# A change to a kernel

A Trainium2 kernel in raw Bass. Each change is traced through the code before it is run; then its result is given, and at the end why.

## The inputs

From the reference program:

~~~python
kernel_name = 'mk_adaln_d1_jaxref_r8_ed8d82'
~~~

The reference program's inputs, by name, type and shape:

~~~text
L0_attn_x: float32 [1, 1024, 256]
L0_attn_Wq: float32 [256, 256]
L0_attn_bq: float32 [256]
L0_attn_Wk: float32 [256, 256]
L0_attn_bk: float32 [256]
L0_attn_Wv: float32 [256, 256]
L0_attn_bv: float32 [256]
L0_attn_Wo: float32 [256, 256]
L0_attn_bo: float32 [256]
L0_attn_slopes: float32 [16]
L0_ffn_router_w: float32 [16, 256]
L0_ffn_expert_bias: float32 [16]
L0_ffn_gate_proj: float32 [16, 256, 224]
L0_ffn_up_proj: float32 [16, 256, 224]
L0_ffn_down_proj: float32 [16, 224, 256]
L0_c: float32 [1, 256]
L0_wmod: float32 [256, 1536]
~~~

## The kernel

This version passes the check below. Parts that the changes do not touch are left out, as marked.

~~~python
from contextlib import ExitStack
import numpy as np
import concourse.bass as bass
from concourse import mybir
F32 = mybir.dt.float32
BF16 = mybir.dt.bfloat16
U32 = mybir.dt.uint32
I32 = mybir.dt.int32
ALU = mybir.AluOpType
ACT = mybir.ActivationFunctionType
AX_X = mybir.AxisListType.X
P = 128
T = 1024
NT = T // P
E = 256
KE = E // P
H = 16
D = E // H
VW = D + 1
CH = 512
NCH = T // CH
TC = CH // P
LN_EPS = 1e-5
GATE_MIN = 0.25
HT = P // D
Q_PARTS = (0, 1, 2, 0, 1, 0)
K_PARTS = (0, 0, 0, 1, 1, 2)
R_QK = 6 * D
R_AL = 6 * TC
R_M = 3
R_ALL = R_QK + R_AL + R_M
W_DIST = T + (NT - 1) * P
DIST0 = (NT - 1) * P
SLOTS = 4
NX = 16
TOPK = 4
INTER = 224
IH = INTER // 2
NTAB = 48
MAX_TILES = (T * TOPK + NX * (P - 1)) // P
def host_constants():
    def bf16_bits(a):
        return (np.ascontiguousarray(a, np.float32).view(np.uint32) >> 16).astype(np.uint16)
    i = np.arange(P)[:, None]
    dist = -np.abs(i - (np.arange(W_DIST)[None, :] - DIST0)).astype(np.float32)
    c = (np.arange(P) % NT)[:, None]
    j = np.arange(T)[None, :]
    same = (j // P) == c
    alibi_key = np.where(same, 0, -np.abs(j - P * c)).astype(np.float32)
    alibi_sign = np.sign(np.arange(NT)[None, :] - c).astype(np.float32)
    t = np.arange(T)
    rows = [((t // P) % TC == k) * 1.0 for k in range(TC)]
    qrows = np.stack(rows * 3 + [r * (t % P) for r in rows] * 3)
    merge = np.zeros((P, NCH * VW), np.float32)
    for g in range(4):
        for d in range(VW):
            merge[32 * g + d, (g % NCH) * VW + d] = 1.0
    return {
        "ident": np.eye(P, dtype=np.float32),
        "dist": dist,
        "alibi_key": alibi_key,
        "alibi_sign": alibi_sign,
        "query_rows": bf16_bits(qrows),
        "one_rows": bf16_bits(np.ones((R_M, T))),
        "triangle": bf16_bits(np.concatenate([np.triu(np.ones((P, P)), 1), np.ones((P, P))], 1)),
        "route": np.concatenate([merge] + [np.broadcast_to(r, (P, r.shape[-1])) for r in (
            np.arange(NX), P * np.arange(NT), np.arange(NTAB), np.arange(P),
            1 + T * np.arange(TOPK)[None, None, :] + P * np.arange(NT)[None, :, None] + np.arange(P)[:, None, None])
            for r in [np.asarray(r).reshape(-1 if np.ndim(r) == 1 else P, *([] if np.ndim(r) == 1 else [-1]))]],
            1).astype(np.float32),
    }
def on_partitions(ap, n):
    return bass.AP(ap.tensor, ap.offset, [[0, n]] + [list(a) for a in ap.ap])
def adaln_block(nc, a, out):
    with ExitStack() as ctx:
        def sb(name, shape, dt=F32):
            return ctx.enter_context(nc.sbuf_tensor(name, shape, dt))
        def sem(name):
            return ctx.enter_context(nc.semaphore(name))
        def dram(name, shape, dt):
            return nc.dram_tensor(name, shape, dt, kind="Internal").ap()
        q_rows = dram("q_rows", [6, H * D, T], BF16)
        k_rows = dram("k_rows", [6, H * D, T], BF16)
# ... lines 84 to 90 left out
        flat_dn = w_dn[:].rearrange("p x k n -> p (x k n)")
        def carver(flat):
            used = [0]
            def carve(shape, dt=F32):
                n = int(np.prod(shape[1:])) * (1 if dt in (F32, U32, I32) else 2) // (1 if dt in (F32, U32, I32) else 4)
                v = flat[0:shape[0], used[0]:used[0] + n]
                used[0] += n
                assert used[0] <= flat.shape[1]
                v = v if dt == F32 else v.bitcast(dt)
                names = "abcdef"[:len(shape) - 1]
                return v.rearrange(f"p ({' '.join(names)}) -> p {' '.join(names)}",
                                   **{c: m for c, m in zip(names[1:], shape[2:])}) if len(shape) > 2 else v
            return carve
# ... lines 104 to 120 left out
        cond = sb("cond", [P, KE])
        cond_silu = sb("cond_silu", [P, KE])
        cond_bc = sb("cond_bc", [P, KE, P])
        modc = sb("modc", [P, 4, KE])
        gates = sb("gates", [P, 2, E])
        qk_bias = sb("qk_bias", [P, 2, KE])
        q_bias_s = sb("q_bias_s", [P, KE])
        v_bias = sb("v_bias", [P, E])
        o_bias = sb("o_bias", [P, E])
        x_bias = sb("x_bias", [P, NX])
        rwT = sb("rwT", [P, KE, NX])
        slopes = sb("slopes", [P, H])
        slope_hc = sb("slope_hc", [P, 1])
        ident = sb("ident", [P, P])
        triangle = sb("triangle", [P, 2, P], BF16)
        route = sb("route", [P, NCH * VW + NX + NT + NTAB + P + NT * TOPK])
        merge = route[:, 0:NCH * VW]
        dist = sb("dist", [P, W_DIST])
        table_call = sb("table_call", [1, 1])
        stats = sb("stats", [P, NT, 6])
        mv = sb("mv", [P, NT, 2])
        std = sb("std", [P, NT])
        rstd = sb("rstd", [P, NT])
        al_sign = sb("al_sign", [P, NT])
        sign_part = sb("sign_part", [P, 3, NT], BF16)
        v_all = sb("v_all", [P, NT, E])
        q_st = sb("q_st", [P, SLOTS, T], BF16)
        k_st = sb("k_st", [P, NCH, SLOTS, T], BF16)
        v_st = sb("v_st", [P, 2, NT, 32])
        bias_t = sb("bias_t", [P, 2, W_DIST])
        bias_d = sb("bias_d", [P, SLOTS, P])
        slope_now = sb("slope_now", [P, 2, 1])
        junk = sb("junk", [P, 2, CH], BF16)
        mx = sb("mx", [P, 2, NT, NCH])
        negm = sb("negm", [P, 2, NT])
        m_rest = sb("m_rest", [P, NT])
        m_part = sb("m_part", [P, 2, R_M, NT], BF16)
        m_row = sb("m_row", [R_M * NT, P], BF16)
        ident_b = sb("ident_b", [P, P], BF16)
        probs = sb("probs", [P, 4, T])
        o_sb = sb("o_sb", [P, CH])
        rsum = sb("rsum", [P, TC, NCH])
        attn = sb("attn", [P, NCH, TC, E])
        al_rest = attn[:].rearrange("p c t e -> p (c t e)")[:, 0:T]
        xn = v_all
        late = carver(bias_t[:].rearrange("p s n -> p (s n)"))
        attT = late([P, 2, KE, P])
        logits = late([P, NT, NX])
# ... lines 169 to 173 left out
        top_s = late([P, NT])
        hot = late([P, NT, TOPK, NX])
        hot_a = late([P, NT, TOPK, NX])
        mask = late([P, NT, NX], BF16)
        before = late([P, NT, NX])
        over = late([P, NX, NT])
        n_tiles = late([P, NX])
        ends = late([P, NX])
        starts = late([P, NX])
        pos = late([P, NT, TOPK])
        pos_i = late([P, NT, TOPK], I32)
        lo_i = late([P, NT, TOPK], I32)
        hi_i = late([P, NT, TOPK], I32)
        lo_f = late([P, NT, TOPK])
        hi_f = late([P, NT, TOPK])
        hot_lo = late([P, 2, P])
        hot_hi = late([P, 2, NTAB])
        tab_f = late([P, NTAB])
        tab_e = late([P, NTAB])
        tab_i = late([P, NTAB, 2], I32)
        exp_f = late([1, NTAB])
        exp_i = late([1, NTAB], I32)
        late = carver(probs[:].rearrange("p s n -> p (s n)"))
        xg = late([P, 4, E])
        xT = late([P, 2, KE, P])
        silu = late([P, 2, INTER])
        hid = late([P, 2, INTER])
        hidT = late([P, 2, 2, P])
        y_sb = late([P, 4, E])
        idx = late([P, 4, 2], I32)
        idx_s = late([P, 4, 1], I32)
        ended = xg.rearrange("p s e -> p (s e)")[0:1, 0:NTAB * NX]
        z_sb = [k_st[:, s // 2].rearrange("p s n -> p (s n)").bitcast(F32)[:, (s % 2) * 1024:(s % 2) * 1024 + 1024]
                for s in range(4)] + [q_st[:].rearrange("p s n -> p (s n)").bitcast(F32)[:, s * 1024:s * 1024 + 1024]
                                      for s in range(2)]
        z_sb = [z.rearrange("p (j e) -> p j e", j=TOPK) for z in z_sb]
        ps = ctx.enter_context(nc.psum_tensor("ps", [P, 8, CH], F32))
        ps_max = [ps[:, 0, :], ps[:, 1, :]]
        ps_st = [ps[:, 2:4, :], ps[:, 4:6, :]]
        ps_o = ps[:, 6, :]
        ps_misc = ps[:, 7, :]
        ps_ot = ps_misc[:, 0:TC * NCH * VW].rearrange("p (t c d) -> p t c d", t=TC, c=NCH)
        x_in = [sem("x_in0"), sem("x_in1")]
        cond_in = sem("cond_in")
        wmod_in = [sem("wmod_in0"), sem("wmod_in1")]
        w_in = [sem(f"w_in{w}") for w in range(4)]
        ident_in = sem("ident_in")
# ... lines 221 to 236 left out
        dve_chain = sem("dve_chain")
# ... lines 238 to 282 left out
        attT_evac = sem("attT_evac")
        y1_ready = sem("y1_ready")
        x2_done = sem("x2_done")
        var2_done = sem("var2_done")
        std2_done = sem("std2_done")
        xn_done = sem("xn_done")
        xn_stored = sem("xn_stored")
        xnT_ready = sem("xnT_ready")
        xnT_evac = sem("xnT_evac")
        logits_ready = sem("logits_ready")
        top_shift = sem("top_shift")
        top_exp = sem("top_exp")
        mask_done = sem("mask_done")
        before_ready = sem("before_ready")
        hot_done = sem("hot_done")
        hot_used = sem("hot_used")
        tab_done = sem("tab_done")
        idx_cp = sem("idx_cp")
        idx_s_cp = sem("idx_s_cp")
        gathered = [sem(f"gathered{s}") for s in range(4)]
        xgT_ready = sem("xgT_ready")
        xT_act = sem("xT_act")
        xT_dve = sem("xT_dve")
        gu_ready = sem("gu_ready")
        silu2_done = sem("silu2_done")
        hid_done = sem("hid_done")
        hidT_ready = sem("hidT_ready")
        hidT_evac = sem("hidT_evac")
        y_ready = sem("y_ready")
        y_evac = sem("y_evac")
        scattered = [sem(f"scattered{s}") for s in range(4)]
# ... lines 314 to 319 left out
        N_GROUPS = 23
        emptied_by = (["dve"] * 3 + ["act", "dve"] * 2 + ["act"] * 16)
        bank_of = [0, 1, 2, 3, 4, 5, 6, 7, 2, 3, 4, 5, 6, 2, 3, 4, 5, 6, 2, 3, 4, 5, 6]
        def count(group, engine):
            return sum(e == engine for e in emptied_by[:group + 1])
        def wait_emptied(eng, group):
            s = dve_evac if emptied_by[group] == "dve" else act_evac
            eng.wait_ge(s, count(group, emptied_by[group]))
        def settle(eng):
            eng.sem_inc(settled, 1)
        def at(i, c, per=SLOTS, k=1):
            return k * (4 * i + c)
        def is0(i):
            return isinstance(i, int) and i == 0
        def steps(eng, step):
            for c in (-2, -1, 0):
                step(0, c)
            with eng.Fori(0, 3) as i:
                for c in range(1, 1 + SLOTS):
                    step(i, c)
            for c in (1, 2, 3):
                step(3, c)
        def tiles(eng, tile, first, last):
            for k in range(first, 8):
                tile(0, k)
            with eng.Fori(2, MAX_TILES // 4) as i:
                for c in range(4):
                    tile(i, c)
            for k in range(MAX_TILES // 4 * 4, last):
                tile(MAX_TILES // 4, k - MAX_TILES // 4 * 4)
        def kind(i, c):
            if isinstance(i, int):
                h = 4 * i + c
                return h + 2 < H, 0 <= h + 1 < H, h >= 0, h >= 1
            return True, True, True, True
        @block.sync
        def _(sp):
            wm = a["wmod"].rearrange("(k p) m -> p k m", p=P)
            for k in range(2):
                sp.dma_start(x_sb[:, 4 * k:4 * k + 4, :],
                             a["x"].rearrange("(t p) e -> p t e", p=P)[:, 4 * k:4 * k + 4, :]).then_inc(x_in[k], 16)
            sp.dma_start(ident[:], a["ident"]).then_inc(ident_in, 16)
            def load_w(n):
                w = a[("Wq", "Wk", "Wv", "Wo")[n]]
                sp.dma_start(w_raw[:, n], w.rearrange("(k p) e -> p k e", p=P)).then_inc(w_in[n], 16)
# ... lines 365 to 371 left out
            sp.dma_start(rw_raw, a["router_w"]).then_inc(router_in, 16)
            sp.dma_start(q_st[R_QK:R_QK + R_AL], a["query_rows"].bitcast(BF16).unsqueeze(1).broadcast_to([R_AL, SLOTS, T])).then_inc(rows_in, 16)
            sp.dma_start(k_st[R_QK + R_AL:R_ALL].rearrange("p c s n -> p (c s) n"),
                         a["one_rows"].bitcast(BF16).unsqueeze(1).broadcast_to([R_M, NCH * SLOTS, T])).then_inc(rows_in, 16)
            def store_qk(n):
                f, first, last = ((0, 0, 2), (0, 2, HT), (1, 0, HT))[n]
                p0, p1 = D * first, D * last
                for w, rows in enumerate((q_rows, k_rows)):
                    sp.wait_ge(qk_split, 4 * f + 2 * w + 2)
                    g = 0
                    for k in (3, 2, 1):
                        src = (qk_part[p0:p1, w, f, 0:k, :] if w == 0 else
                               qk_part[p0:p1, w, f, 3 - k:4 - k, :].broadcast_to([p1 - p0, k, T]))
                        sp.dma_start(rows[g:g + k, P * f + p0:P * f + p1, :].rearrange("g r t -> r g t"),
                                     src).then_inc(qk_stored[n], 16)
                        g += k
            def load_qk(i, c):
                s, h = c % SLOTS, at(i, c)
                sp.dma_start(q_st[0:R_QK, s, :], q_rows[:, bass.ds(h * D, D), :]).then_inc(st_in[s], 16)
                for ch in range(NCH):
                    sp.dma_start(k_st[0:R_QK, ch, s, :], k_rows[:, bass.ds(h * D, D), :]).then_inc(st_in[s], 16)
            def load_al(i, c):
                s, h = c % SLOTS, at(i, c)
                for ch in range(NCH):
                    sp.dma_start(k_st[R_QK:R_QK + R_AL, ch, s, :], al_rows[:, bass.ds(h * NT + ch * TC, TC), :]).then_inc(al_ld[s], 16)
# ... lines 397 to 459 left out
            def evac_qk(n, g, w, f, ch):
                act.wait_ge(pe_group, g + 1)
                if n >= 2:
                    act.wait_ge(qk_rest, n - 1)
                bias = q_bias_s[:, f:f + 1] if w == 0 else qk_bias[:, 1, f:f + 1]
                act.activation(qk_f[:, n % 2], ps[:, bank_of[g], :], ACT.Identity, bias=bias,
                               scale=D ** -0.5 if w == 0 else 1.0).then_inc(act_evac, 1)
                act.wait_ge(act_evac, count(g, "act"))
                act.copy(qk_part[:, w, f, 0, CH * ch:CH * ch + CH], qk_f[:, n % 2]).then_inc(qk_first, 1)
            def second_part(n, w, f, ch):
                act.wait_ge(qk_rest, n + 1)
                act.copy(qk_part[:, w, f, 1, CH * ch:CH * ch + CH], qk_r[:, n % 2]).then_inc(qk_second, 1)
            def make_bias_t(i, c, third):
                if not (isinstance(i, int) and 4 * i + c < 2):
                    act.wait_ge(max_used, at(i, c - 1, k=16))
                settle(act)
                w = W_DIST // 3
                act.activation(bias_t[:, c % 2, w * third:w * third + w], dist[:, w * third:w * third + w], ACT.Identity,
                               scale=slopes[:, bass.ds(at(i, c), 1)]).then_inc(bias_t_done if third < 2 else bias_a_done, 1)
# ... lines 479 to 522 left out
            def evac_o(i, c):
                act.wait_ge(pv_done, at(i, c, k=4) + 4)
                if not (is0(i) and c == 0):
                    act.wait_ge(ot_ready, at(i, c) + 1)
                act.copy(o_sb[:], ps_o).then_inc(o_evac, 1)
            def evac_rows(i, g):
                act.wait_ge(mT_ready, at(i, g) + 1)
                if not (is0(i) and g == 0):
                    act.wait_ge(m_stored, at(i, g, k=16))
                act.copy(m_row[:], ps_misc[0:R_M * NT, 256:256 + P]).then_inc(m_evac, 1)
# ... lines 533 to 570 left out
        def _(pool):
# ... lines 572 to 579 left out
            pool.dma_start(triangle[:].rearrange("p a b -> p (a b)"), a["triangle"].bitcast(BF16)).then_inc(late_in, 16)
            pool.dma_start(route[:], a["route"]).then_inc(late_in, 16)
            pool.memset(v_st[:], 0.0).then_inc(v_init, 1)
            pool.wait_ge(v_init, 1)
            pool.memset(v_st[:, :, :, D:D + 1], 1.0).then_inc(v_init, 1)
            def take_slope(i, c):
                if not (isinstance(i, int) and 4 * i + c < 2):
                    pool.wait_ge(bias_d_done, at(i, c) - 1)
                pool.tensor_copy(slope_now[:, c % 2, :], slopes[:, bass.ds(at(i, c), 1)]).then_inc(slope_cp, 1)
                pool.wait_ge(slope_cp, at(i, c) + 1)
            def make_bias_p(i, c):
                s = c % 2
                w = 2 * W_DIST // 3
                pool.wait_ge(max_used, at(i, c - 1, k=16))
                settle(pool)
                pool.tensor_scalar(bias_t[:, s, w:], dist[:, w:], slope_now[:, s, :], None, ALU.mult).then_inc(bias_p_done, 1)
            def make_bias_d(i, c):
                s = c % 2
                if not isinstance(i, int) or 4 * i + c >= SLOTS:
                    pool.wait_ge(st_ready, at(i, c - 3, k=NT))
                settle(pool)
                pool.tensor_scalar(bias_d[:, c % SLOTS, :], dist[:, DIST0:DIST0 + P], slope_now[:, s, :], None,
                                   ALU.mult).then_inc(bias_d_done, 1)
            def stage_v(i, c):
                if not isinstance(i, int) or 4 * i + c >= 2:
                    pool.wait_ge(pv_done, at(i, c - 1, k=4))
                pool.tensor_copy(v_st[:, c % 2, :, 0:D], v_all[:, :, bass.ds(at(i, c, k=D), D)]).then_inc(v_staged, 1)
            chain = [0]
            def link(ins):
                chain[0] += 1
                ins.then_inc(pool_chain, 1)
                pool.wait_ge(pool_chain, chain[0])
# ... lines 612 to 616 left out
            def third_part(n, w, f, ch):
                pool.wait_ge(qk_second, n + 1)
                pool.tensor_tensor(qk_part[:, w, f, 2, CH * ch:CH * ch + CH], qk_r[:, n % 2],
                                   qk_part[:, w, f, 1, CH * ch:CH * ch + CH], ALU.subtract).then_inc(qk_split, 1)
            def rest_of(n, w, f, ch):
                pool.wait_ge(qk_first, n + 1)
                pool.wait_ge(qk_split, n - 1)
                pool.tensor_tensor(qk_r[:, n % 2], qk_f[:, n % 2], qk_part[:, w, f, 0, CH * ch:CH * ch + CH],
                                   ALU.subtract).then_inc(qk_rest, 1)
# ... lines 626 to 649 left out
            pool.wait_ge(raw_mod, 1)
            pool.tensor_scalar(modc[:, 3, :], modc[:, 3, :], 1.0, None, ALU.add).then_inc(raw_mod, 1)
            pool.wait_ge(act_evac, count(GATE, "act"))
            link(pool.tensor_scalar(gsign[:], gates[:], 0.0, 2.0, ALU.is_ge, ALU.mult))
# ... lines 654 to 657 left out
            pool.wait_ge(act_evac, count(WO, "act"))
            pool.tensor_tensor(wo_sb[:], wT[:, 3], gates[:, 0:1, :].broadcast_to([P, KE, E]), ALU.mult).then_inc(wo_done, 1)
            link(pool.tensor_tensor(o_bias[:], o_bias[:], gates[:, 0, :], ALU.mult))
            pool.wait_ge(xh_done, NT)
            pool.tensor_tensor(x_sb[:], x_sb[:], o_bias[:].unsqueeze(1).broadcast_to([P, NT, E]), ALU.add).then_inc(xg_done, 1)
            def load_expert(i, c):
                n = at(i, c)
                for half, name in enumerate(("gate_proj", "up_proj")):
                    pool.dma_start(w_gu[:, bass.ds(n, 1), :, INTER * half:INTER * half + INTER],
                                   a[name][bass.ds(n, 1)].rearrange("x (k p) n -> p x k n", p=P)).then_inc(w_done, 16)
                pool.dma_start(w_dn[0:IH, bass.ds(n, 1), :, :],
                               a["down_proj"][bass.ds(n, 1)].rearrange("x (k p) n -> p x k n", p=IH)).then_inc(w_done, 16)
# ... lines 670 to 689 left out
            def tile(i, c):
                k = 4 * i + c if isinstance(i, int) else None
                if k is None or 0 <= k + 3 < MAX_TILES:
# ... lines 693 to 696 left out
                    settle(pool)
                    pool.tensor_copy(idx[:, s, :].unsqueeze(1), tab_i[:, bass.ds(at(i, c + 3), 1), :]).then_inc(idx_cp, 1)
                    pool.wait_ge(idx_cp, at(i, c + 3) + 1)
                    settle(pool)
# ... lines 701 to 703 left out
                if k is None or 0 <= k - 3 < MAX_TILES:
                    s = (c - 3) % 4
                    pool.wait_ge(y_evac, at(i, c - 3) + 1)
                    settle(pool)
                    pool.tensor_copy(idx_s[:, s, :].unsqueeze(1), tab_i[:, bass.ds(at(i, c - 3), 1), 1:2]).then_inc(idx_s_cp, 1)
                    pool.wait_ge(idx_s_cp, at(i, c - 3) + 1)
                    settle(pool)
# ... lines 711 to 715 left out
        def _(dve):
# ... lines 717 to 719 left out
            def link(ins):
                chain[0] += 1
                ins.then_inc(dve_chain, 1)
                dve.wait_ge(dve_chain, chain[0])
# ... lines 724 to 730 left out
            link(last)
            dve.tensor_scalar(std[:], mv[:, :, 1], LN_EPS, None, ALU.add).then_inc(var_done, 1)
            dve.wait_ge(std_done, 1)
            link(dve.reciprocal(rstd[:], std[:]))
            for t in range(NT):
                dve.tensor_scalar(xh[:, t, :], x_sb[:, t, :], mv[:, t, 0:1], rstd[:, t:t + 1],
                                  ALU.subtract, ALU.mult).then_inc(xh_done, 1)
            for w in range(2):
                dve.wait_ge(pe_group, WQ + w + 1)
# ... lines 740 to 746 left out
            dve.tensor_copy(al_part[:, 3:6, :].rearrange("p g (j n) -> p g j n", n=P),
                            sign_part[:].unsqueeze(3).broadcast_to([P, 3, NT, P])).then_inc(sign_done, 1)
            dve.wait_ge(pe_group, MODA + 1)
            dve.tensor_copy(modc[:, 0:2, :].rearrange("p m k -> p (m k)"), ps[:, bank_of[MODA], 0:2 * KE]).then_inc(dve_evac, 1)
            dve.wait_ge(dve_evac, MODA + 1)
            dve.tensor_scalar(modc[:, 1, :], modc[:, 1, :], 1.0, None, ALU.add).then_inc(mod_done, 1)
            dve.wait_ge(mod_done, 1)
            for ch in range(NCH):
                g = XT + KE * ch + 1
                dve.wait_ge(pe_group, g + 1)
                dve.tensor_scalar(hT[:, 1, CH * ch:CH * ch + CH], ps[:, bank_of[g], :], modc[:, 1, 1:2], modc[:, 0, 1:2],
                                  ALU.mult, ALU.add).then_inc(dve_evac, 1)
            dve.tensor_copy(cond_bc[:], cond_silu[:].unsqueeze(2).broadcast_to([P, KE, P])).then_inc(bc_done, 1)
            dve.tensor_copy(ident_b[:], ident[:])
            dve.wait_ge(consts_in, 16 * 4)
            dve.tensor_scalar(q_bias_s[:], qk_bias[:, 0, :], D ** -0.5, None, ALU.mult).then_inc(q_bias_done, 1)
            for n in range(4):
                w, ch = n // 2, n % 2
# ... lines 765 to 771 left out
            def step(i, c):
                maxima, rows, _, output = kind(i, c)
                g = c + 2
                for q in range(NT):
                    if maxima:
# ... lines 777 to 782 left out
                        for half in range(NCH):
# ... lines 784 to 787 left out
                            dve.tensor_tensor_reduce(
                                junk[:, half, :], ps_max[half], bias_t[:, g % 2, off:off + CH], 1.0, -3.0e38,
                                ALU.add, ALU.max, mx[:, g % 2, q, half:half + 1]).then_inc(max_used, 1)
                            if rows and n == 0:
                                total_max(i, c + 1)
# ... lines 793 to 800 left out
            def total_max(i, g):
                dve.wait_ge(max_used, at(i, g, k=16) + 16)
                dve.tensor_reduce(negm[:, g % 2, :], mx[:, g % 2], AX_X, ALU.max, negate=True).then_inc(negm_done, 1)
            def split_rows(i, g, n):
                full, rest, part = negm[:, g % 2, :], m_rest[:], m_part[:, g % 2]
                if n == 0:
                    dve.wait_ge(negm_done, at(i, g) + 1)
                    settle(dve)
                else:
                    dve.wait_ge(m_chain, at(i, g, k=4) + n)
                (dve.tensor_copy(part[:, 0, :], full) if n == 0 else
                 dve.tensor_tensor(rest, full, part[:, 0, :], ALU.subtract) if n == 1 else
                 dve.tensor_copy(part[:, 1, :], rest) if n == 2 else
                 dve.tensor_tensor(part[:, 2, :], rest, part[:, 1, :], ALU.subtract)).then_inc(m_chain, 1)
            def normalise(i, c):
                dve.wait_ge(ot_ready, at(i, c) + 2)
                if not (is0(i) and c == 0):
                    dve.wait_ge(ot_used, at(i, c) + 1)
                dve.reciprocal(rsum[:], ps_ot[:, :, :, D]).then_inc(ot_recip, 1)
                dve.wait_ge(ot_recip, at(i, c) + 1)
                dve.tensor_tensor(attn[:, :, :, bass.ds(at(i, c, k=D), D)].rearrange("p c t d -> p t c d"),
                                  ps_ot[:, :, :, 0:D], rsum[:].unsqueeze(3).broadcast_to([P, TC, NCH, D]),
                                  ALU.mult).then_inc(ot_used, 1)
            steps(dve, step)
            normalise(3, 3)
            for t in range(NT):
                hf = t // TC
                dve.wait_ge(y1_ready, t + 1)
                dve.wait_ge(xg_done, 1)
                dve.tensor_tensor(x_sb[:, t, :], ps[:, 2 + t % 2, 0:E], x_sb[:, t, :], ALU.add).then_inc(x2_done, 1)
                dve.wait_ge(x2_done, t + 1)
                last = dve.bn_stats(stats[:, t, :], x_sb[:, t, :])
                if t % TC == TC - 1:
# ... lines 834 to 837 left out
                    dve.tensor_scalar(std[:, TC * hf:TC * hf + TC], mv[:, TC * hf:TC * hf + TC, 1], LN_EPS, None,
                                      ALU.add).then_inc(var2_done, 1)
                    dve.wait_ge(std2_done, hf + 1)
                    link(dve.reciprocal(rstd[:, TC * hf:TC * hf + TC], std[:, TC * hf:TC * hf + TC]))
                    for n in range(TC * hf, TC * hf + TC):
                        dve.tensor_scalar(xn[:, n, :], x_sb[:, n, :], mv[:, n, 0:1], rstd[:, n:n + 1],
                                          ALU.subtract, ALU.mult).then_inc(xn_done, 1)
            dve.wait_ge(late_in, 16 * 3)
            for hf in range(NCH):
                dve.wait_ge(logits_ready, hf + 1)
                link(dve.tensor_tensor(logits[:, TC * hf:TC * hf + TC, :],
                                       ps[:, hf, 0:TC * NX].rearrange("p (t x) -> p t x", t=TC),
                                       x_bias[:].unsqueeze(1).broadcast_to([P, TC, NX]), ALU.add))
                for t in range(TC * hf, TC * hf + TC):
                    last = dve.max(top8[:, t, :], logits[:, t, :])
                link(last)
                for t in range(TC * hf, TC * hf + TC):
                    last = dve.max_index(top8_i[:, t, :], top8[:, t, :], logits[:, t, :])
            link(last)
            col = [NCH * VW]
            def consts(n):
                col[0] += n
                return route[:, col[0] - n:col[0]]
            c_experts, c_sizes, c_tiles, c_slots, c_rows = (consts(n) for n in (NX, NT, NTAB, P, NT * TOPK))
            link(dve.tensor_copy(top_i, top8_i[:, :, 0:TOPK]))
            link(dve.tensor_tensor(hot, top_i.unsqueeze(3).broadcast_to([P, NT, TOPK, NX]),
                                   c_experts.unsqueeze(1).unsqueeze(1).broadcast_to([P, NT, TOPK, NX]), ALU.is_equal))
            link(dve.tensor_reduce(before, hot.rearrange("p t j x -> p t x j"), AX_X, ALU.add))
            dve.tensor_copy(mask, before).then_inc(mask_done, 1)
            dve.tensor_tensor(top_w, top8[:, :, 0:TOPK], top8[:, :, 0:1].broadcast_to([P, NT, TOPK]),
                              ALU.subtract).then_inc(top_shift, 1)
            dve.wait_ge(top_exp, 1)
            link(dve.tensor_reduce(top_s, top_e, AX_X, ALU.add))
            link(dve.reciprocal(top_s, top_s))
            dve.tensor_tensor(top_w, top_e, top_s.unsqueeze(2).broadcast_to([P, NT, TOPK]), ALU.mult)
            dve.wait_ge(before_ready, 1)
            counts = ps[:, 3, 0:NX]
            link(dve.tensor_tensor(over, counts.unsqueeze(2).broadcast_to([P, NX, NT]),
                                   c_sizes.unsqueeze(1).broadcast_to([P, NX, NT]), ALU.is_gt))
            link(dve.tensor_reduce(n_tiles, over, AX_X, ALU.add))
            dve.memset(starts, 1.0)
            link(dve.tensor_copy(before, ps[:, 2, 0:P].rearrange("p (t x) -> p t x", t=NT)))
            link(dve.tensor_tensor_scan(ends, starts, n_tiles, 0.0, ALU.mult, ALU.add))
            link(dve.tensor_tensor(starts, ends, n_tiles, ALU.subtract))
            link(dve.tensor_scalar(starts, starts, float(P), None, ALU.mult))
            link(dve.tensor_tensor(before, before, starts.unsqueeze(1).broadcast_to([P, NT, NX]), ALU.add))
            link(dve.tensor_tensor(hot_a, hot, before.unsqueeze(2).broadcast_to([P, NT, TOPK, NX]), ALU.mult))
            link(dve.tensor_reduce(pos, hot_a, AX_X, ALU.add))
            link(dve.tensor_copy(pos_i, pos))
            dve.tensor_scalar(hi_i, pos_i, 7, None, ALU.logical_shift_right)
            link(dve.tensor_scalar(lo_i, pos_i, P - 1, None, ALU.bitwise_and))
            dve.tensor_copy(hi_f, hi_i)
            link(dve.tensor_copy(lo_f, lo_i))
            for n in range(NT * TOPK):
                t, j = n // TOPK, n % TOPK
                if n >= 2:
                    dve.wait_ge(hot_used, n - 1)
                dve.tensor_scalar(hot_lo[:, n % 2, :], c_slots, lo_f[:, t, j:j + 1], None, ALU.is_equal).then_inc(hot_done, 1)
                dve.tensor_scalar(hot_hi[:, n % 2, :], c_tiles, hi_f[:, t, j:j + 1], c_rows[:, n:n + 1],
                                  ALU.is_equal, ALU.mult).then_inc(hot_done, 1)
            link(dve.tensor_tensor(ended.rearrange("p (k x) -> p k x", k=NTAB), ends[0:1].unsqueeze(1).broadcast_to([1, NTAB, NX]),
                                   c_tiles[0:1].unsqueeze(2).broadcast_to([1, NTAB, NX]), ALU.is_le))
            link(dve.tensor_reduce(exp_f, ended.rearrange("p (k x) -> p k x", k=NTAB), AX_X, ALU.add))
            link(dve.tensor_scalar(exp_f, exp_f, float(NX - 1), None, ALU.min))
            link(dve.tensor_copy(exp_i, exp_f))
            dve.wait_ge(hot_used, NT * TOPK)
            link(dve.tensor_copy(tab_f, ps[:, 4, 0:NTAB]))
            link(dve.tensor_scalar(tab_e, tab_f, 0.0, 2.0 * TOPK * T, ALU.is_equal, ALU.mult))
            link(dve.scalar_tensor_tensor(out=tab_f, in0=tab_f, scalar=-1.0, in1=tab_e, op0=ALU.add, op1=ALU.add))
            link(dve.tensor_copy(tab_i[:, :, 1], tab_f))
            dve.tensor_scalar(tab_i[:, :, 0], tab_i[:, :, 1], T - 1, None, ALU.bitwise_and).then_inc(tab_done, 1)
            def tile(i, c):
                k = 4 * i + c if isinstance(i, int) else None
                if k is None or k + 1 < MAX_TILES:
                    dve.wait_ge(xgT_ready, at(i, c + 1) + 1)
                    if k is None or k + 1 >= 2:
                        dve.wait_ge(gu_ready, at(i, c + 1) - 1)
                    dve.tensor_scalar(xT[:, (c + 1) % 2, 1, :], ps[:, 1, 0:P], modc[:, 3, 1:2], modc[:, 2, 1:2],
                                      ALU.mult, ALU.add).then_inc(xT_dve, 1)
                if k is None or 0 <= k < MAX_TILES:
                    dve.wait_ge(silu2_done, at(i, c) + 1)
                    if k is None or k >= 2:
                        dve.wait_ge(hidT_ready, at(i, c) - 1)
                    dve.tensor_tensor(hid[:, c % 2, :], silu[:, c % 2, :], ps[:, 2 + c % 2, INTER:2 * INTER],
                                      ALU.mult).then_inc(hid_done, 1)
                if k is None or 0 <= k - 2 < MAX_TILES:
                    s = (c - 2) % 4
                    dve.wait_ge(y_ready, at(i, c - 2) + 1)
                    if k is None or k - 2 >= 4:
                        dve.wait_ge(scattered[s], (i + (c - 2) // 4) * 16)
                    dve.tensor_tensor(y_sb[:, s, :], ps[:, 6 + c % 2, 0:E], gates[:, 1, :], ALU.mult).then_inc(y_evac, 1)
            tiles(dve, tile, -1, MAX_TILES + 2)
            for t in range(NT):
# ... lines 931 to 939 left out
        def _(pe):
            def group(g):
                b = bank_of[g]
                if b in bank_of[:g]:
                    wait_emptied(pe, max(n for n in range(g) if bank_of[n] == b))
                return ps[:, b, :]
            def transpose_w(w, g):
                pe.wait_ge(w_in[w], 16)
                b = group(g)
                for k in range(KE):
                    for f in range(KE):
                        last = pe.transpose(b[:, k * E + f * P:k * E + f * P + P],
                                            w_raw[:, w, f, k * P:k * P + P], ident[:])
                last.then_inc(pe_group, 1)
            def modulations(b, first, n):
                for m in range(KE * n):
                    for k in range(KE):
                        o = (KE * first + m) * P
                        last = pe.matmul(b[:, m:m + 1], wmod[:, k, o:o + P], cond_silu[:, k:k + 1],
                                         start=(k == 0), stop=(k == KE - 1))
                return last
            def project_t(g, w, f, ch, k):
                b = group(g) if k == 0 else ps[:, bank_of[g], :]
                ins = pe.matmul(b, wT[:, w, k, f * P:f * P + P], hT[:, k, CH * ch:CH * ch + CH],
                                start=(k == 0), stop=(k == KE - 1))
                if k == KE - 1:
                    ins.then_inc(pe_group, 1)
# ... lines 967 to 1041 left out
            def loaded(i, c):
                pe.wait_ge(st_in[c % SLOTS], 48 * (i + c // SLOTS) + 48)
            def scores(i, c, q, half):
                s = c % SLOTS
                if q == 0 and half == 0:
                    loaded(i, c)
                n = 2 * q + half
                if n >= 2 or not (is0(i) and c == 0):
                    pe.wait_ge(max_used, at(i, c, k=16) + n - 1)
                pe.matmul(ps_max[half], q_st[0:R_QK, s, q * P:q * P + P],
                          k_st[0:R_QK, 0, s, CH * half:CH * half + CH], start=True, stop=True).then_inc(max_ready, 1)
            def scores_t(i, c, j):
                s = c % SLOTS
                if j == 0:
                    pe.wait_ge(m_in, at(i, c, k=16) + 16)
                    pe.wait_ge(al_ld[s], 32 * (i + c // SLOTS) + 32)
                    pe.wait_ge(bias_d_done, at(i, c) + 1)
                if j >= 2 or not (is0(i) and c == 0):
                    pe.wait_ge(exp_done, at(i, c, k=NT) + j - 1)
                for ch in range(NCH):
                    pe.matmul(ps_st[j % 2][:, ch, :], k_st[0:R_ALL, ch, s, j * P:j * P + P],
                              q_st[0:R_ALL, s, CH * ch:CH * ch + CH], start=True, stop=j // TC != ch)
            def own_tile(i, c, j):
                t = j % TC
                pe.matmul(ps_st[j % 2][:, j // TC, t * P:t * P + P], ident[:], bias_d[:, c % SLOTS, :],
                          start=False, stop=True).then_inc(st_ready, 1)
# ... lines 1068 to 1080 left out
            def rows_t(i, g):
                pe.wait_ge(m_chain, at(i, g, k=4) + 4)
                if not (is0(i) and g < 2):
                    pe.wait_ge(ot_used, at(i, g) - 1)
                if is0(i) and g == 0:
                    pe.wait_ge(act_evac, count(Q0, "act"))
                pe.matmul(ps_misc[0:R_M * NT, 256:256 + P], m_part[:, g % 2].rearrange("p r i -> p (r i)"), ident_b[:],
                          start=True, stop=True).then_inc(mT_ready, 1)
            def merge_o(i, c):
                pe.wait_ge(o_evac, at(i, c) + 1)
                if not (is0(i) and c == 0):
                    pe.wait_ge(ot_used, at(i, c) + 1)
                nr = c + 2
                if not (isinstance(i, int) and 4 * i + nr >= H):
                    pe.wait_ge(m_evac, at(i, nr) + 1)
                for t in range(TC):
                    last = pe.matmul(ps_ot[:, t].rearrange("p c d -> p (c d)"), o_sb[:, t * P:t * P + P], merge[:],
                                     start=True, stop=True)
                last.then_inc(ot_ready, 1)
# ... lines 1100 to 1121 left out
            for g in range(4):
                hf, k = g // KE, g % KE
                pe.wait_ge(xn_done, TC * hf + TC)
                for t in range(TC):
                    last = pe.transpose(ps[:, 4 + g, t * P:t * P + P], xn[:, TC * hf + t, k * P:k * P + P], ident[:])
                last.then_inc(xnT_ready, 1)
            for hf in range(NCH):
                pe.wait_ge(xnT_evac, KE * hf + KE)
                for t in range(TC):
                    for k in range(KE):
                        last = pe.matmul(ps[:, hf, t * NX:t * NX + NX], hT[:, k, (TC * hf + t) * P:(TC * hf + t) * P + P],
                                         rwT[:, k, :], start=(k == 0), stop=(k == KE - 1))
                last.then_inc(logits_ready, 1)
            pe.wait_ge(mask_done, 1)
            flat_mask = mask.rearrange("p t x -> p (t x)")
            for n in range(1, NT):
                pe.matmul(ps[:, 2, n * NX:P], triangle[:, 1, :], flat_mask[:, 0:P - n * NX], start=(n == 1), stop=False,
                          skip_group_check=True)
            pe.matmul(ps[:, 2, 0:P], triangle[:, 0, :], flat_mask, start=False, stop=True, skip_group_check=True)
            for n in range(NT):
                last = pe.matmul(ps[:, 3, 0:NX], triangle[:, 1, :], mask[:, n, :], start=(n == 0), stop=(n == NT - 1))
            last.then_inc(before_ready, 1)
            for n in range(NT * TOPK):
                pe.wait_ge(hot_done, 2 * n + 2)
                pe.matmul(ps[:, 4, 0:NTAB], hot_lo[:, n % 2, :], hot_hi[:, n % 2, :], start=(n == 0),
                          stop=(n == NT * TOPK - 1)).then_inc(hot_used, 1)
            pe.wait_ge(tab_done, 1)
            pe.wait_ge(w_done, 16 * 3 * NX)
            def expert(i, c):
                return pe.value_load(exp_i[0:1, bass.ds(at(i, c), 1)], min_val=0, max_val=NX - 1)
            def tile(i, c):
                k = 4 * i + c if isinstance(i, int) else None
                if k is None or 0 <= k < MAX_TILES:
                    e = expert(i, c)
                if k is None or k + 1 < MAX_TILES:
                    s = (c + 1) % 4
                    pe.wait_ge(gathered[s], (i + (c + 1) // 4) * 16 + 16)
                    if k is None or k + 1 >= 1:
                        pe.wait_ge(xT_act, at(i, c + 1))
                        pe.wait_ge(xT_dve, at(i, c + 1))
                    for kk in range(KE):
                        last = pe.transpose(ps[:, kk, 0:P], xg[:, s, kk * P:kk * P + P], ident[:])
                    last.then_inc(xgT_ready, 1)
                if k is None or 0 <= k - 1 < MAX_TILES:
# ... lines 1166 to 1168 left out
                    for kk in range(2):
                        last = pe.transpose(ps[0:IH, 4 + (c - 1) % 2, kk * P:kk * P + P],
                                            hid[:, (c - 1) % 2, kk * IH:kk * IH + IH], ident[:])
                    last.then_inc(hidT_ready, 1)
                if k is None or 0 <= k < MAX_TILES:
# ... lines 1174 to 1193 left out
_INPUTS = {"x": "L0_attn_x", "Wq": "L0_attn_Wq", "Wk": "L0_attn_Wk", "Wv": "L0_attn_Wv", "Wo": "L0_attn_Wo",
# ... lines 1195 to 1198 left out
def kernel(**inputs):
# ... lines 1200 to 1205 left out
    aps = {n: nc.dram_tensor(f"in_{n}", v.shape, mybir.dt.from_np(v.dtype), kind="ExternalInput").ap()
           for n, v in arrays.items()}
    out = nc.dram_tensor("out_0", (T, E), F32, kind="ExternalOutput").ap()
# ... lines 1209 to 1212 left out
~~~

## The check

Each version is built for the chip and then run in the instruction-level simulator with its race detector on. The run must end, and the outputs must be finite and agree with the reference within bounds. A version can fail by a data race, a semaphore race, a deadlock, NaN or inf, wrong values, a read of memory that it has not written, or a refusal by the build. The simulator fills memory that was never written with NaN and refuses most reads of bytes that still belong to an earlier tile.

## Change 1, to the kernel above

~~~diff
--- before.py
+++ after.py
@@ -65,7 +65,7 @@
         "triangle": bf16_bits(np.concatenate([np.triu(np.ones((P, P)), 1), np.ones((P, P))], 1)),
         "route": np.concatenate([merge] + [np.broadcast_to(r, (P, r.shape[-1])) for r in (
             np.arange(NX), P * np.arange(NT), np.arange(NTAB), np.arange(P),
-            1 + T * np.arange(TOPK)[None, None, :] + P * np.arange(NT)[None, :, None] + np.arange(P)[:, None, None])
+            np.arange(1, P + 1)[:, None], np.arange(NT * TOPK))
             for r in [np.asarray(r).reshape(-1 if np.ndim(r) == 1 else P, *([] if np.ndim(r) == 1 else [-1]))]],
             1).astype(np.float32),
     }
@@ -133,7 +133,7 @@
         slope_hc = sb("slope_hc", [P, 1])
         ident = sb("ident", [P, P])
         triangle = sb("triangle", [P, 2, P], BF16)
-        route = sb("route", [P, NCH * VW + NX + NT + NTAB + P + NT * TOPK])
+        route = sb("route", [P, NCH * VW + NX + NT + NTAB + P + 1 + NT * TOPK])
         merge = route[:, 0:NCH * VW]
         dist = sb("dist", [P, W_DIST])
         table_call = sb("table_call", [1, 1])
@@ -186,10 +186,9 @@
         hi_i = late([P, NT, TOPK], I32)
         lo_f = late([P, NT, TOPK])
         hi_f = late([P, NT, TOPK])
-        hot_lo = late([P, 2, P])
-        hot_hi = late([P, 2, NTAB])
         tab_f = late([P, NTAB])
         tab_e = late([P, NTAB])
+        slots_b = late([P, P], BF16)
         tab_i = late([P, NTAB, 2], I32)
         exp_f = late([1, NTAB])
         exp_i = late([1, NTAB], I32)
@@ -202,6 +201,10 @@
         y_sb = late([P, 4, E])
         idx = late([P, 4, 2], I32)
         idx_s = late([P, 4, 1], I32)
+        tab_n = NT * TOPK
+        late = carver(probs[:].rearrange("p s n -> p (s n)"))
+        hot_lo = late([P, tab_n, P], BF16)
+        hot_hi = late([P, 2, tab_n, NTAB], BF16)
         ended = xg.rearrange("p s e -> p (s e)")[0:1, 0:NTAB * NX]
         z_sb = [k_st[:, s // 2].rearrange("p s n -> p (s n)").bitcast(F32)[:, (s % 2) * 1024:(s % 2) * 1024 + 1024]
                 for s in range(4)] + [q_st[:].rearrange("p s n -> p (s n)").bitcast(F32)[:, s * 1024:s * 1024 + 1024]
@@ -295,7 +298,7 @@
         mask_done = sem("mask_done")
         before_ready = sem("before_ready")
         hot_done = sem("hot_done")
-        hot_used = sem("hot_used")
+        table_ready = sem("table_ready")
         tab_done = sem("tab_done")
         idx_cp = sem("idx_cp")
         idx_s_cp = sem("idx_s_cp")
@@ -858,7 +861,7 @@
             def consts(n):
                 col[0] += n
                 return route[:, col[0] - n:col[0]]
-            c_experts, c_sizes, c_tiles, c_slots, c_rows = (consts(n) for n in (NX, NT, NTAB, P, NT * TOPK))
+            c_experts, c_sizes, c_tiles, c_slots, c_token, c_code = (consts(n) for n in (NX, NT, NTAB, P, 1, NT * TOPK))
             link(dve.tensor_copy(top_i, top8_i[:, :, 0:TOPK]))
             link(dve.tensor_tensor(hot, top_i.unsqueeze(3).broadcast_to([P, NT, TOPK, NX]),
                                    c_experts.unsqueeze(1).unsqueeze(1).broadcast_to([P, NT, TOPK, NX]), ALU.is_equal))
@@ -888,21 +891,27 @@
             link(dve.tensor_scalar(lo_i, pos_i, P - 1, None, ALU.bitwise_and))
             dve.tensor_copy(hi_f, hi_i)
             link(dve.tensor_copy(lo_f, lo_i))
-            for n in range(NT * TOPK):
-                t, j = n // TOPK, n % TOPK
-                if n >= 2:
-                    dve.wait_ge(hot_used, n - 1)
-                dve.tensor_scalar(hot_lo[:, n % 2, :], c_slots, lo_f[:, t, j:j + 1], None, ALU.is_equal).then_inc(hot_done, 1)
-                dve.tensor_scalar(hot_hi[:, n % 2, :], c_tiles, hi_f[:, t, j:j + 1], c_rows[:, n:n + 1],
-                                  ALU.is_equal, ALU.mult).then_inc(hot_done, 1)
+            link(dve.tensor_copy(slots_b, c_slots))
+            dve.tensor_tensor(hot_hi[:, 0], hi_f.rearrange("p t j -> p (t j)").unsqueeze(2).broadcast_to([P, tab_n, NTAB]),
+                              c_tiles.unsqueeze(1).broadcast_to([P, tab_n, NTAB]), ALU.is_equal).then_inc(hot_done, 1)
+            dve.wait_ge(hot_done, 1)
+            dve.tensor_tensor(hot_hi[:, 1], hot_hi[:, 0], c_code.unsqueeze(2).broadcast_to([P, tab_n, NTAB]),
+                              ALU.mult).then_inc(hot_done, 1)
+            dve.wait_ge(hot_done, 2)
+            dve.tensor_scalar(hot_hi[:, 0], hot_hi[:, 0], c_token, None, ALU.mult).then_inc(hot_done, 1)
+            for n in range(tab_n):
+                dve.tensor_scalar(hot_lo[:, n, :], slots_b, lo_f[:, n // TOPK, n % TOPK:n % TOPK + 1], None,
+                                  ALU.is_equal).then_inc(hot_done, 1)
             link(dve.tensor_tensor(ended.rearrange("p (k x) -> p k x", k=NTAB), ends[0:1].unsqueeze(1).broadcast_to([1, NTAB, NX]),
                                    c_tiles[0:1].unsqueeze(2).broadcast_to([1, NTAB, NX]), ALU.is_le))
             link(dve.tensor_reduce(exp_f, ended.rearrange("p (k x) -> p k x", k=NTAB), AX_X, ALU.add))
             link(dve.tensor_scalar(exp_f, exp_f, float(NX - 1), None, ALU.min))
             link(dve.tensor_copy(exp_i, exp_f))
-            dve.wait_ge(hot_used, NT * TOPK)
+            dve.wait_ge(table_ready, 1)
             link(dve.tensor_copy(tab_f, ps[:, 4, 0:NTAB]))
             link(dve.tensor_scalar(tab_e, tab_f, 0.0, 2.0 * TOPK * T, ALU.is_equal, ALU.mult))
+            link(dve.scalar_tensor_tensor(out=tab_f, in0=ps[:, 4, NTAB:2 * NTAB], scalar=float(P), in1=tab_f,
+                                          op0=ALU.mult, op1=ALU.add))
             link(dve.scalar_tensor_tensor(out=tab_f, in0=tab_f, scalar=-1.0, in1=tab_e, op0=ALU.add, op1=ALU.add))
             link(dve.tensor_copy(tab_i[:, :, 1], tab_f))
             dve.tensor_scalar(tab_i[:, :, 0], tab_i[:, :, 1], T - 1, None, ALU.bitwise_and).then_inc(tab_done, 1)
@@ -1141,10 +1150,11 @@
             for n in range(NT):
                 last = pe.matmul(ps[:, 3, 0:NX], triangle[:, 1, :], mask[:, n, :], start=(n == 0), stop=(n == NT - 1))
             last.then_inc(before_ready, 1)
-            for n in range(NT * TOPK):
-                pe.wait_ge(hot_done, 2 * n + 2)
-                pe.matmul(ps[:, 4, 0:NTAB], hot_lo[:, n % 2, :], hot_hi[:, n % 2, :], start=(n == 0),
-                          stop=(n == NT * TOPK - 1)).then_inc(hot_used, 1)
+            for n in range(tab_n):
+                pe.wait_ge(hot_done, 4 + n)
+                last = pe.matmul(ps[:, 4, 0:2 * NTAB], hot_lo[:, n, :], hot_hi[:, :, n, :], start=(n == 0),
+                                 stop=(n == tab_n - 1))
+            last.then_inc(table_ready, 1)
             pe.wait_ge(tab_done, 1)
             pe.wait_ge(w_done, 16 * 3 * NX)
             def expert(i, c):
~~~

### Trace

1. The hunks, in order.
- `host_constants`: the 32 per-partition row constants become one token column (1 to 128) and a row of codes `np.arange(NT * TOPK)`.
- `route` gains one column.
- `late` on `bias_t` loses `hot_lo` and `hot_hi` and gains `slots_b`.
- A third carver, over `probs`, makes `hot_lo` [P, 32, 128] and `hot_hi` [P, 2, 32, 48], both bf16.
- Semaphore `hot_used` becomes `table_ready`.
- The `consts` split gains `c_token` and `c_code`.
- The DVE one-hot loop becomes three wide instructions plus 32 `hot_lo` writes. The wait on `hot_used` becomes one on `table_ready`, and one `scalar_tensor_tensor` joins the two table halves.
- The PE loop waits `4 + n` and writes 96 columns of bank 4.

2. Route shapes. NCH*VW = 2*17 = 34, then 16 + 8 + 48 + 128 + 1 + 32 = 267 columns. The host list has a [128, 1] column, which `reshape(P, -1)` keeps, and a 1-D row of 32 broadcast to [128, 32]. The split order (NX, NT, NTAB, P, 1, 32) matches the host order. `route` is loaded whole by the pool DMA, and DVE waits `late_in` at 48 before this part. The layout agrees.

3. Space in `bias_t`. The removed views held 256 + 96 words and `slots_b` takes 64, so the carver uses less than before. In `probs` (4096 words per partition) `hot_lo` takes 32*128/2 = 2048 words and `hot_hi` 2*32*48/2 = 1536, so 3584 in all. The carver's assertion holds.

4. DVE one-hot chain. `hi_f` and `lo_f` are written before the `link` on `lo_f`; a further `link` covers `slots_b`. DVE is strict FIFO by the Trainium skill, and the link on a later instruction's completion precedes the read of `hi_f`. Then `hot_hi[:, 0]` is written (`hot_done` 1, waited), `hot_hi[:, 1]` reads it (2, waited), and `hot_hi[:, 0]` is scaled in place by `c_token` (3). The `hot_lo` writes read only `slots_b` and `lo_f`. These chains carry their own waits.

5. Counts to PE. `hot_lo[:, 0]` raises `hot_done` to 4, and PE trip 0 waits for 4. Trip 15 waits for 19, and trip 31 waits for 35 = 3 + 32. The last equals the total, so no deadlock arises, and each trip sees its own `hot_lo` and both finished `hot_hi` halves.

6. Matmul legality. Stationary `hot_lo[:, n, :]` is [128, 128] bf16; moving `hot_hi[:, :, n, :]` is [128, 2, 48], 96 elements; output is 96 fp32 columns in bank 4, 384 bytes. Both operands are bf16. Token values up to 128 and codes up to 31 are exact in bf16, and the accumulation is fp32 with `start` only at n = 0. The added `scalar_tensor_tensor` takes one PSUM input and one SBUF input, which meets the PSUM page's limit of one tensor input from PSUM. It comes after `table_ready`.

7. What did the move to `probs` put under the new views? The old contents were the attention probabilities, and DVE is past `y1_ready` for all tiles. The first `late` on `probs` starts with `xg = late([P, 4, E])`, words 0 to 1023. The new carver starts again at word 0, so `hot_lo` covers words 0 to 2047, with 64 words for each n. `hot_lo` and `xg` share bytes.

8. Who uses `xg` before the table is finished? `ended = xg.rearrange("p s e -> p (s e)")[0:1, 0:NTAB * NX]`, that is 768 words of partition 0: 3072 bytes, exactly `hot_lo[0:1, 0:12, :]` at 256 bytes per n.

9. Is the write of `ended` ordered after the PE reads? DVE order: the 32 `hot_lo` writes, then `link(dve.tensor_tensor(ended..., ALU.is_le))`, then three more links, and only then `dve.wait_ge(table_ready, 1)`. In the removed loop DVE waited `hot_used` up to 30 before its last `hot_lo` write, and those buffers lay in `bias_t`, away from `ended`. Both protections are gone.

10. The events in numbers. PE trip 0 reads `hot_lo[:, 0, :]`, partition 0 included, after `hot_done` >= 4; trips 0 to 11 read the shared bytes. DVE raises `hot_done` to 35 and writes `ended` with no count from PE between. `dve_chain`, on which `link` waits, is fed by DVE itself. `hot_done` runs only from DVE to PE. PE trips 0 to 11 and the `ended` write are therefore unordered: a write-after-read race in SBUF. A lucky schedule in which PE keeps up changes the values little, but not the missing order.

11. Gather and `table_ready`. The later users of `xg`, `xT`, `silu` and the rest sit behind `tab_done` on the PE path; DVE raises it after `table_ready`, which the last matmul increments. PE matmuls complete in program order by the Trainium skill. Pool's gather lines are left out.

12. Values. The old constant was `1 + T*j + P*t + p` = 1 + p + 128*(t + 8*j). The new one is token p + 1 plus 128 times `c_code[n]`, with n = 4t + j. For t = 2, j = 0 the old row minus one is 256 + p; the new one is 128*8 + p = 1024 + p, and `bitwise_and` with 1023 gives p, a token of tile 0. For t = 1, j = 0 it gives 512 + p where 128 + p is due. So the code order is wrong as well, and the token table is finite but wrong on any schedule.

13. Ranking. Two faults stand: the unordered overwrite of `hot_lo` by `ended`, and the code order t-major where the table needs t + 8j. The missing order holds on every schedule, and a race detector meets it when `ended` is written, before any output can be compared. The wrong values would be the failure if the overlap went unreported. The forecast is a data race in SBUF.

Verdict before the run: it fails with a data race (chance of passing: 2 in 100).

### Result

The version failed with a data race.

~~~text
RaceCondition: Single-core race (core 0)
WRITE(probs) without proper synchronization with prior op READ(probs) which is PE instruction #1143, but this WRITE is only synchronized with PE instructions through #1142.
Prior Instruction I-4316 :  PE Matmult wait:S[hot_done]>=4 out=[dt.float32@ps_set+2048:[[4096, 128], [1, 96]]] in=[dt.bfloat16@probs_set+4096:[[8192, 128], [1536, 2], [1, 48]], dt.bfloat16@probs_set:[[8192, 128], [1, 128]]] start_tensor_calc=True stop_tensor_calc=False tile_size=(128, 128) tile_position=(0, 0) 
Current Instruction I-2767 : DVE TensorTensor out=[dt.float32@probs_set:[[4096, 1], [1, 768]]] in=[dt.float32@bias_t_set+2232:[[3840, 1], [0, 48], [1, 16]], dt.float32@route_set+58:[[267, 1], [1, 48], [0, 16]]] op=AluOpType.is_le  update:S[dve_chain]++1
~~~

## Trying a fix

Steps 9 and 10 found it: PE #1143, waiting `hot_done` >= 4, is trip 0's reader, and I-2767 writes `ended`, 768 words of partition 0. The `table_ready` wait must precede that write. Step 12's order fault needs codes t + 8j.

~~~diff
--- before.py
+++ after.py
@@ -66,5 +66,5 @@
         "route": np.concatenate([merge] + [np.broadcast_to(r, (P, r.shape[-1])) for r in (
             np.arange(NX), P * np.arange(NT), np.arange(NTAB), np.arange(P),
-            np.arange(1, P + 1)[:, None], np.arange(NT * TOPK))
+            np.arange(1, P + 1)[:, None], np.arange(NT * TOPK).reshape(TOPK, NT).T.ravel())
             for r in [np.asarray(r).reshape(-1 if np.ndim(r) == 1 else P, *([] if np.ndim(r) == 1 else [-1]))]],
             1).astype(np.float32),
@@ -903,4 +903,5 @@
                 dve.tensor_scalar(hot_lo[:, n, :], slots_b, lo_f[:, n // TOPK, n % TOPK:n % TOPK + 1], None,
                                   ALU.is_equal).then_inc(hot_done, 1)
+            dve.wait_ge(table_ready, 1)
             link(dve.tensor_tensor(ended.rearrange("p (k x) -> p k x", k=NTAB), ends[0:1].unsqueeze(1).broadcast_to([1, NTAB, NX]),
                                    c_tiles[0:1].unsqueeze(2).broadcast_to([1, NTAB, NX]), ALU.is_le))
@@ -908,5 +909,4 @@
             link(dve.tensor_scalar(exp_f, exp_f, float(NX - 1), None, ALU.min))
             link(dve.tensor_copy(exp_i, exp_f))
-            dve.wait_ge(table_ready, 1)
             link(dve.tensor_copy(tab_f, ps[:, 4, 0:NTAB]))
             link(dve.tensor_scalar(tab_e, tab_f, 0.0, 2.0 * TOPK * T, ALU.is_equal, ALU.mult))
~~~

The last matmul raises `table_ready`, so all 32 reads of `hot_lo` precede the `ended` write. All 35 `hot_done` increments come before the moved wait, so it cannot deadlock. The transposed codes give j * NT + t at n = 4t + j, restoring 1 + T*j + P*t + p; every value up to 128 is exact in bf16. No space total changes. A further overlap on `probs` at a left-out line is the remaining risk, and a small one. Chance of passing: 91 in 100.

The patched version passed the check.

The pass confirms that the `table_ready` wait ahead of the `ended` write closes the race; the patched version was not run on a chip. The patch cures the fault. The try's "must precede" is too strong: `ended` on words apart from the new views would need no such wait. The patch gives up the overlap of the `ended` chain, down to `exp_i`, with the PE table matmuls, and it waits for all 32 although trips 0 to 11 alone read the shared bytes. The code-row hunk was not tested alone.

## Why change 1 failed

The deciding rule, from code and message: a write must be ordered, by a wait of its own or through other waits, after every earlier read of the same bytes by another engine. Before the change `hot_lo` lay in `bias_t`, apart from `ended`, so no wait was needed there. On a chip the engines run independently, and the Trainium skill's overview calls unsynchronized access to the same memory a real hazard, so a lagging PE could read overwritten one-hots.

The trace in hindsight. The forecast was right, by the real cause. Steps 7 to 10 decided it: shared words, the 3072 bytes, and no count from PE's table matmuls before the write.

Step 10 is false in "`hot_done` runs only from DVE to PE": DVE itself waits on it at 1 and 2. The finding stands, since those waits say nothing about PE. Step 10 also says a schedule in which PE keeps up "changes the values little"; with all reads done first, the overwrite changes none.

Step 12's second fault, codes 4t + j where t + 8j is due, is correct arithmetic, but the race ended the run before any comparison. The patched version mends it together with the race, so no run shows that fault by itself. Step 11 left Pool's gather open because its lines are left out; the pass of the patched version reports no race there.

To carry over. When a buffer read by another engine is moved onto reused words, list every view already cut from those words, and check that each later write to the shared bytes is ordered after that reader's last read of them, directly or through other waits.
